# A change to a kernel

A Trainium2 kernel in raw Bass. Each change is traced through the code before it is run; then its result is given, and at the end why.

## The inputs

The reference program's inputs, by name, type and shape:

~~~text
x: float32 [4, 256, 256]
fside_BxSxS_0: float32 [4, 256, 256]
cond_512: float32 [4, 64]
L0_cond_w: float32 [256]
L0_cond_u: float32 [256]
L0_attn_W: float32 [256, 256]
L0_attn_g1: float32 [16]
L0_attn_g2: float32 [16]
L0_attn_g3: float32 [16]
L0_cond2_w: float32 [256]
L0_cond2_u: float32 [256]
L0_ffn_weight: bfloat16 [256, 256]
L0_ffn_bias: bfloat16 [256]
L1_cond_w: float32 [256]
L1_cond_u: float32 [256]
L1_attn_w_q: float32 [256, 256]
L1_attn_w_k: float32 [256, 256]
L1_attn_w_v: float32 [256, 256]
L1_attn_w_o: float32 [256, 256]
L1_cond2_w: float32 [256]
L1_cond2_u: float32 [256]
L1_ffn_w1: float32 [1024, 256]
L1_ffn_w2: float32 [256, 1024]
~~~

## The kernel

This version passes the check below. Parts that the changes do not touch are left out, as marked.

~~~python
from contextlib import ExitStack
import numpy as np
import concourse.bass as bass
from concourse import mybir
ALU = mybir.AluOpType
ACT = mybir.ActivationFunctionType
AX = mybir.AxisListType.X
F32 = mybir.dt.float32
BF16 = mybir.dt.bfloat16
F16 = mybir.dt.float16
UP = 1024.0
FP8 = mybir.dt.float8e4
P = 128
B, T, C = 4, 256, 256
HALF = C // P
TT = T // P
SEG = HALF * T
N = B * SEG
H, D = 16, 16
SLOT = 32
CH = 4
PAIRS = H // 2
LAYERS = 4
HID = 4 * C
EXP30 = float(np.exp(np.float32(30.0)))
# ... lines 26 to 29 left out
BLOCKED = -1e30
QSCALE = float(D) ** -0.5
# ... lines 32 to 43 stand in the diff
    "qkproj_done", "vproj_done", "v_ones", "rope_done", "qkp_done", "padq_done", "v1_done", "qtr_done", "qTb_done", "ktr_done",
    "kT1_done", "kTb_done", "mx_mm_done", "negmax_done", "qre_done", "qT1_done", "s1_done", "e1_done",
    "pv1_done", "rows1_done", "turned1_done", "y1_done", "ytr1_done", "yT1_done", "out1_done",
# ... lines 47 to 50 left out
def build(nc, xT_d, kT_d, vec_d, cond_d, gains_d, gcol_d, attn0_d, ffn0_d, bias0_d, attn1_d, w1_d, w2_d,
          ident_d, rope_d, out_d):
    ctx = ExitStack()
    with ctx:
        def sb(name, shape, dt=F32):
            return ctx.enter_context(nc.sbuf_tensor(name, shape, dt))
        S = {n: ctx.enter_context(nc.semaphore(n)) for n in LOADS + STEPS}
# ... lines 58 to 66 stand in the diff
        mid = sb("mid", [P, RING, 2, SEG])
        fwd = sb("fwd", [P, RING, 2, SEG])
        bwd = sb("bwd", [P, RING, 2, SEG])
# ... lines 70 to 74 left out
        fb = sb("fb", [P, B])
        dtf = sb("dtf", [P, B])
        ew = sb("ew", [P, LAYERS, HALF])
        dw = sb("dw", [P, LAYERS, HALF])
        dec = sb("dec", [P, LAYERS, B, HALF])
# ... lines 80 to 92 stand in the diff
        w8 = sb("w8", [P, HALF, C], BF16)
        w8q = sb("w8q", [P, HALF, C], FP8)
        bias8 = sb("bias8", [P, HALF], BF16)
        rope = sb("rope", [P, TT, 2, D])
        kp = sb("kp", [P, 2, 2 * TT * H, SLOT])
# ... lines 98 to 106 stand in the diff
        sq = kp[:, 0, TT * H:TT * H + TT * H // 2, :].rearrange("p a b -> p (a b)")
        ss = sb("ss", [P, TT * H])
        rs = sb("rs", [P, TT * H])
# ... lines 110 to 123 left out
        rot1 = [G[1][:, i * SEG:(i + 1) * SEG].rearrange("p (h d) -> p h d", d=D) for i in range(2)]
        rot2 = [G[1][:, (2 + i) * SEG:(3 + i) * SEG].rearrange("p (h d) -> p h d", d=D) for i in range(2)]
        w1a = G[0][:, :].rearrange("p (h n c) -> p h n c", h=HALF, n=4)
# ... lines 127 to 134 stand in the diff
        xrnd = [fwd[:, 0, i, :].rearrange("p (u c) -> p u c", u=TT) for i in range(2)]
        xqb = [mid[:, 0, i, 0:SEG // 2].bitcast(BF16).rearrange("p (u c) -> p u c", u=TT) for i in range(2)]
        xqT = [bwd[:, 0, i // 2, (i % 2) * SEG // 2:(i % 2 + 1) * SEG // 2].bitcast(BF16)
# ... lines 138 to 144 left out
        hqT = [kT[:, HID + i * HID // 2:HID + (i + 1) * HID // 2].bitcast(BF16) for i in range(2)]
        PS = ctx.enter_context(nc.psum_tensor("PS", [P, 4, 512], F32))
        PM = ctx.enter_context(nc.psum_tensor("PM", [P, 2, 512], F32))
# ... lines 148 to 157 stand in the diff
        def steps1(p, lag):
            return [n for at, n in WKV1.items() if at + lag == p]
# ... lines 160 to 163 left out
        def vt_col(buf, row):
            return vt[:, buf, row, :]
# ... lines 166 to 171 stand in the diff
        AT_K = (-13, -9, 3, 11)
        TILES = B * TT
# ... lines 174 to 192 left out
        def due(slots, p):
            return [i for i, at in enumerate(slots) if at == p]
# ... lines 195 to 198 left out
        def _(sp):
# ... lines 200 to 215 left out
            sp.wait_ge(S["scan_done"], 4 * LAYERS * B)
            sp.wait_ge(S["m_done"], LAYERS * B)
            sp.dma_start(w1f, w1_d).then_inc(S["ld_w1"], 16)
            sp.dma_start(w2f, w2_d).then_inc(S["ld_w2"], 16)
# ... lines 220 to 225 left out
        def _(pool):
            count = [0]
            def link(ins):
                count[0] += 1
                ins.then_inc(S["pool_chain"], 1)
                pool.wait_ge(S["pool_chain"], count[0])
            def wkv(n):
                l, b, r = wkv_at(n)
                pool.wait_ge(S["mv_done"], n + 1)
                pool.wait_ge(S["scan_done"], 4 * n + 2)
                nc.gpsimd.dma_start(fwd[:, r], mid[:, r], accum_op=ALU.add).then_inc(S[f"mid_added{r}"], 16)
# ... lines 237 to 253 stand in the diff
            pool.wait_ge(S["decay_exp"], 2)
            for l in range(LAYERS):
                nc.gpsimd.tensor_tensor(dec[:, l], dw[:, l, None, :].broadcast_to([P, B, HALF]),
                                        dtf[:, :, None].broadcast_to([P, B, HALF]),
                                        ALU.mult).then_inc(S["decay_ready"], 1)
# ... lines 259 to 277 stand in the diff
            for u in range(TT):
                at = D + 1 + u
                link(nc.gpsimd.memset(kp[half[1], :, TT * H + u * H:TT * H + (u + 1) * H, at:at + 1], BLOCKED))
                link(nc.gpsimd.memset(kp[half[0], :, u * H:(u + 1) * H, at:at + 1], 1.0))
            for b in range(2):
                nc.gpsimd.memset(kp[:, b, kq, D:D + 1], 0.0).then_inc(S["padq_done"], 1)
            wkv(10)
            for p in SLOTS1:
                if p + 3 in AT_QK[2:]:
                    b = AT_QK.index(p + 3)
                    pool.wait_ge(S["qre_done"], b - 1)
                    nc.gpsimd.memset(kp[:, b % 2, kq, D:D + 1], 0.0).then_inc(S["padq_done"], 1)
# ... lines 290 to 292 left out
        def _(act):
            nc.scalar.preload_act_table_set("exp_and_others")
            def tanh(s, b):
                if s == 0:
                    act.wait_ge(S[f"ld_x{b}"], 16)
                else:
                    act.wait_ge(S["x_done"], B * (s - 1) + b + 1)
                if s == 1:
                    act.wait_ge(S["proj0_done"], b + 1)
# ... lines 302 to 305 left out
                nc.scalar.activation(sg[:, seg(b)], xT[:, seg(b)], ACT.Tanh, scale=0.5).then_inc(S["tanh_done"], 1)
            def prepare(n):
                l, b, r = wkv_at(n)
                if RING <= n < RING + EARLY:
                    act.wait_ge(S["den_early"], n - RING + 1)
                elif n >= RING + EARLY:
                    act.wait_ge(S[f"mid_added{r}"], added(n - RING))
                for h in range(HALF):
                    nc.scalar.activation(mid[:, r, 0, h * T:(h + 1) * T], kT[:, seg(b, h * T, T)], ACT.Exp,
                                         bias=vec[:, 1, l, h:h + 1]).then_inc(S["prep_done"], 1)
                if n == 0:
                    act.wait_ge(S["decay_ready"], 1 + LAYERS)
                if n >= 2:
                    act.wait_ge(S["scan_done"], 4 * (n - 1))
                nc.scalar.activation(DT[n % 2][:, 0:SEG].rearrange("p (h t) -> p h t", t=T)[:, :, 1:T],
                                     dec[:, l, b, :, None].broadcast_to([P, HALF, T - 1]),
                                     ACT.Copy).then_inc(S["prep_done"], 1)
            def wkv(n):
                l, b, r = wkv_at(n)
                if n < EARLY:
                    act.wait_ge(S["den_early"], n + 1)
                else:
                    act.wait_ge(S[f"back_added{r}"], added(n))
                nc.scalar.activation(fwd[:, r, 0], fwd[:, r, 0], ACT.Ln, bias=lnmin[:]).then_inc(S["ln_done"], 1)
                act.wait_ge(S["ln_done"], n + 1)
# ... lines 331 to 337 stand in the diff
                    act.wait_ge(S["decay_exp"], 1)
                    nc.scalar.activation(dw[:], ew[:], ACT.Exp, scale=-1.0).then_inc(S["decay_exp"], 1)
                    act.wait_ge(S["cond_sum"], 1)
                    nc.scalar.activation(cth[:], csum[:], ACT.Tanh, scale=0.5).then_inc(S["cond_tanh"], 1)
                    act.wait_ge(S["decay_edge"], 2)
# ... lines 343 to 345 left out
                tanh(0, b)
            nc.scalar.preload_act_table_set("natural_log_exp_and_others")
# ... lines 348 to 359 stand in the diff
                act.wait_ge(S["pads_set"], 3)
                nc.scalar.activation(rs[:], ss[:], ACT.Ln, scale=1.0 / D, bias=epsc[:]).then_inc(S["rs0_done"], 1)
                act.wait_ge(S["rs0_done"], 2 * b + 1)
                nc.scalar.activation(rs[:], rs[:], ACT.Exp, scale=-0.5).then_inc(S["rs0_done"], 1)
            def kT_copy(b):
                act.wait_ge(S["ktr0_done"], b + 1)
                if b >= 2:
                    act.wait_ge(S["qk0_done"], PAIRS * (b - 1))
# ... lines 368 to 390 stand in the diff
                    prepare(n)
                if p < B * PAIRS:
                    act.wait_ge(S["qk0_done"], p + 1)
                    if p >= 4:
                        act.wait_ge(S["pv0_done"], (p - 4) // 2 + 1)
                    if p % 2 == 0:
                        nc.scalar.activation(E[:, p % 4], PS[:, 2 * (p % 2):2 * (p % 2) + 2, :], ACT.Exp,
                                             bias=negc[:], scale=escale[:]).then_inc(S["e0_done"], 1)
                    else:
                        q = p // 2
                        if q >= 2:
                            act.wait_ge(S["vcols_done"], q - 1)
                        for i in range(2):
# ... lines 404 to 418 stand in the diff
            tanh(1, B - 1)
            for b in range(B):
                act.wait_ge(S["ffn0_done"], b + 1)
                nc.scalar.activation(y8[:, b], PS[:, b, :], ACT.Copy, scale=sc8[:, 5:6]).then_inc(S["y8_done"], 1)
# ... lines 423 to 438 left out
            def square(t):
# ... lines 440 to 442 left out
                if t == 4:
                    act.wait_ge(S["pv1_done"], B * CH)
                nc.scalar.activation(hsq[t], hrelu[t], ACT.Square).then_inc(S["sqr_done"], 1)
            def x3_copy(b):
                act.wait_ge(S["tok_done"], b + 1)
                nc.scalar.activation(x3tok[b], PM[:, 1, :].rearrange("p (u c) -> p u c", u=TT),
                                     ACT.Copy).then_inc(S["x3_done"], 1)
            for p in SLOTS1:
# ... lines 451 to 467 left out
                if 0 <= p < B * PAIRS:
                    if p >= 4:
                        act.wait_ge(S["pv1_done"], (p - 4) // 2 + 1)
                    for i in range(2):
                        act.wait_ge(S["s1_done"], 2 * p + i + 1)
                        nc.scalar.activation(E[:, p % 4, i, 0:384], PS[:, i, 0:384], ACT.Exp,
                                             scale=QSCALE).then_inc(S["e1_done"], 1)
# ... lines 475 to 482 stand in the diff
                    nc.scalar.activation(vt[:, bb % 3, :, 0:D], PM[:, 0, :].rearrange("p (h d) -> p h d", d=D),
                                         ACT.Copy).then_inc(S["v1_done"], 1)
                for bb in due(AT_Q, p):
# ... lines 486 to 488 left out
                    nc.scalar.activation(qTb[bb % 2], PM[:].rearrange("p k (c t) -> p (k c) t", t=T),
                                         ACT.Copy).then_inc(S["qTb_done"], 1)
                for bb in due(AT_K, p):
# ... lines 492 to 496 left out
                    nc.scalar.activation(kTb[bb % 2], PM[:].rearrange("p k (c t) -> p (k c) t", t=T),
                                         ACT.Copy).then_inc(S["kTb_done"], 1)
                    nc.scalar.activation(kT1[bb % 3][:], PM[:].rearrange("p k (c t) -> p (k c) t", t=T),
                                         ACT.Copy).then_inc(S["kT1_done"], 1)
                if j == 5 and 0 <= b + 1 < B:
# ... lines 502 to 505 left out
                    nc.scalar.activation(qT1[bb % 2][:, :, :], PM[:].rearrange("p k (c t) -> p (k c) t", t=T),
                                         ACT.Copy).then_inc(S["qT1_done"], 1)
# ... lines 508 to 510 left out
        def _(dve):
            count = [0]
            def link(ins):
                count[0] += 1
                ins.then_inc(S["dve_chain"], 1)
                dve.wait_ge(S["dve_chain"], count[0])
            def gate(n):
                l, b, r = wkv_at(n)
                dve.wait_ge(S["rec_done"], n + 1)
                if n < EARLY:
                    dve.wait_ge(S["num_early"], n + 1)
                nc.vector.scalar_tensor_tensor(G[l][:, seg(b)], fwd[:, r, 0], 1e8, fwd[:, r, 1], ALU.min,
                                               ALU.mult).then_inc(S["gate_ready"], 1)
            def inputs(n):
# ... lines 525 to 554 stand in the diff
                link(nc.vector.tensor_tensor(fwd[:, r, i], fwd[:, r, i], bwd[:, r, i], ALU.add))
                dve.wait_ge(S["mv_done"], n + 1)
# ... lines 557 to 563 stand in the diff
                for n in steps(p, 2):
                    for i in range(2):
                        behind(n, i)
            def gated(s, b):
                dve.wait_ge(S["tanh_done"], B * s + b + 1)
# ... lines 569 to 582 stand in the diff
                                                         rs[:, :, None].broadcast_to([P, TT * H, D]),
                                                         ALU.mult, ALU.mult)
                ins.then_inc(S["k0_done"], 1)
            def low_parts(b):
                dve.wait_ge(S["kT0_done"], 2 * b + 2)
                rows = PM[:].rearrange("p k (c t) -> p (k c) t", t=T)
                nc.vector.scalar_tensor_tensor(khl[b % 2], khigh[b % 2], gcol[:, 2:3], rows, ALU.mult,
                                               ALU.add).then_inc(S["qT0_done"], 1)
                nc.vector.scalar_tensor_tensor(qlow[b % 2], rows, gq[:], qhigh[b % 2], ALU.mult,
                                               ALU.subtract).then_inc(S["qT0_done"], 1)
            def residual(done, n, s, b):
                dve.wait_ge(S[done], n)
                nc.vector.tensor_tensor(xT[:, seg(b)], PM[:, 1, :], xT[:, seg(b)], ALU.add).then_inc(S["x_done"], 1)
            dve.wait_ge(S["ld_cond"], 16)
            nc.vector.tensor_reduce(csum[:], cond[:], AX, ALU.add).then_inc(S["cond_sum"], 1)
# ... lines 598 to 608 left out
            dve.wait_ge(S["cond_sum"], 1)
            link(nc.vector.tensor_tensor(gg, gains[:, 0], gains[:, 1], ALU.mult))
            link(nc.vector.tensor_reduce(gmax[:], gg, AX, ALU.max, apply_absolute_value=True))
            link(nc.vector.tensor_scalar(gmax[:], gmax[:], 1e-30, None, ALU.max))
            nc.vector.tensor_scalar(negc[:], gmax[:], -(D ** 0.5), None, ALU.mult)
# ... lines 614 to 634 stand in the diff
                b, c = divmod(q, CH)
                dve.wait_ge(S["sums_done"], q + 1)
# ... lines 637 to 660 stand in the diff
                link(nc.vector.tensor_reduce(pm[:, b:b + 1], sg[:, seg(b)], AX, ALU.max, apply_absolute_value=True))
            def weight8():
# ... lines 663 to 665 left out
                link(nc.vector.reciprocal(sc8[:, 6:7], sc8[:, 2:3]))
                nc.vector.tensor_scalar(w8q[:], w8[:], sc8[:, 6:7], None, ALU.mult,
# ... lines 668 to 675 stand in the diff
                    gated_max(p - B * PAIRS - 5)
                if 1 <= p <= B * PAIRS and (p - 1) % 2 == 0:
# ... lines 678 to 694 stand in the diff
                    link(nc.vector.tensor_copy(identb[:], ident[:]))
# ... lines 696 to 704 left out
            for b in range(B):
                nc.vector.tensor_scalar(xq8[:, seg(b)], sg[:, seg(b)], sc8[:, 7:8], None,
                                        ALU.mult, saturate=False).then_inc(S["xq8_done"], 1)
            for b in range(B):
# ... lines 709 to 712 left out
                nc.vector.tensor_tensor(xT[:, seg(b)], xT[:, seg(b)], y8[:, b], ALU.add).then_inc(S["x_done"], 1)
                if 1 <= b <= 2:
                    gated(2, b - 1)
            def rotary(b, u):
# ... lines 717 to 722 left out
                rows, hd = 2 * H, D // 2
# ... lines 724 to 726 left out
                nc.vector.tensor_tensor(rot2[u][:, :, hd:D], ps[:, :, 0:hd],
                                        rope[:, u, 1, None, hd:D].broadcast_to([P, rows, hd]),
                                        ALU.mult).then_inc(S["rope_done"], 1)
                dve.wait_ge(S["rope_done"], TT * b + u + 1)
                dve.wait_ge(S["padq_done"], b + 1)
                for n in range(2):
                    nc.vector.tensor_tensor(kp[:, b % 2, (n * TT + u) * H:(n * TT + u + 1) * H, 0:D],
                                            rot1[u][:, n * H:(n + 1) * H, :], rot2[u][:, n * H:(n + 1) * H, :],
                                            ALU.add).then_inc(S["qkp_done"], 1)
# ... lines 736 to 744 left out
            def heads_out(q):
# ... lines 746 to 758 stand in the diff
                dve.wait_ge(S["ld_w2"], 16)
                nc.vector.tensor_reduce(wsc[:, 1:2], w2f, AX, ALU.add,
                                        apply_absolute_value=True).then_inc(S["wabs_done"], 1)
            def weight_scale():
# ... lines 763 to 765 left out
                nc.vector.reciprocal(wsc[:, 4:6], wsc[:, 2:4]).then_inc(S["wscale_done"], 1)
# ... lines 767 to 871 left out
        def _(pe):
            def project0(b):
                pe.wait_ge(S["a_done"], b + 1)
                if b == 0:
                    pe.wait_ge(S["ld_attn0"], 16)
                else:
                    pe.wait_ge(S["qT0_done"], 2 * b)
                for u in range(TT):
                    for k in range(HALF):
                        ins = nc.tensor.matmul(PM[:, 0, u * C:(u + 1) * C], sg[:, seg(b, k * T + u * P, P)],
                                               w0[:, 0, k, :], start=(k == 0), stop=(k == HALF - 1))
                ins.then_inc(S["proj0_done"], 1)
            def turn(b, first, done, wait):
                for s, n in wait:
                    pe.wait_ge(S[s], n)
                for c in range(CH):
                    for u in range(TT):
                        src = kp[:, b % 2, first + u * H + 4 * c:first + u * H + 4 * c + 4, :]
                        at = (c % 2) * T + u * P
                        ins = nc.tensor.transpose(PM[:, c // 2, at:at + P], src.rearrange("p g s -> p (g s)"), ident[:])
                ins.then_inc(S[done], 1)
            def scores0(p):
                b, j = divmod(p, PAIRS)
                c = j // 2
                if j == 0:
                    pe.wait_ge(S["qT0_done"], 2 * b + 2)
                if p >= 2:
                    pe.wait_ge(S["e0_done"], exps(p - 1))
                for u in range(TT):
                    for i in range(2):
                        r = SLOT * (2 * (j % 2) + i)
                        for n, q in enumerate((qhigh, qlow)):
                            ins = nc.tensor.matmul(PS[:, 2 * (p % 2) + i, u * T:(u + 1) * T],
                                                   khl[b % 2][r:r + SLOT, c, u * P:(u + 1) * P],
                                                   q[b % 2][r:r + SLOT, c, :], start=(n == 0), stop=(n == 1))
                ins.then_inc(S["qk0_done"], 1)
# ... lines 908 to 918 stand in the diff
            def turn_rows(q, ready, done):
# ... lines 920 to 923 left out
                ins.then_inc(S[done], 1)
            def turn_y(b, done, wait):
                for s, n in wait:
                    pe.wait_ge(S[s], n)
                for h in range(HALF):
                    for u in range(TT):
                        ins = nc.tensor.transpose(PM[:, 1, h * T + u * P:h * T + (u + 1) * P],
                                                  ytok[:, u, h * P:(h + 1) * P], ident[:])
                ins.then_inc(S[done], 1)
            def project_out(w, ready, n, done):
                pe.wait_ge(S[ready], n)
                for o in range(HALF):
                    for k in range(HALF):
                        ins = nc.tensor.matmul(PM[:, 1, o * T:(o + 1) * T], w[:, k, o * P:(o + 1) * P], yT[:, k, :],
                                               start=(k == 0), stop=(k == HALF - 1))
                ins.then_inc(S[done], 1)
# ... lines 940 to 945 left out
            for p in range(SLOTS0):
                b, j = divmod(p, PAIRS)
# ... lines 948 to 964 stand in the diff
                    nc.tensor.matmul(PM[:, 0, 0:P], sc8[:, 0:1].broadcast_to([P, P]), ident[:],
# ... lines 966 to 1058 left out
            def token_rows(b):
# ... lines 1060 to 1066 left out
                for n, tile in enumerate((sg, xT)):
                    for u in range(TT):
                        for k in range(HALF):
                            at = u * C + k * P
                            ins = nc.tensor.transpose(PM[:, n, at:at + P], tile[:, seg(b, k * T + u * P, P)], ident[:])
                ins.then_inc(S["tok_done"], 1)
            def turn_x(b):
                pe.wait_ge(S["xqb_done"], b + 1)
                for u in range(TT):
                    for k in range(HALF):
                        at = (u * HALF + k) * P
# ... lines 1078 to 1172 left out
    both = np.stack([np.concatenate([cos, cos], 1), np.concatenate([-sin, sin], 1)], 1)
    return np.ascontiguousarray(both.reshape(TT, P, 2, D).transpose(1, 0, 2, 3).astype(np.float32))
def kernel(x, fside_BxSxS_0, cond_512, L0_cond_w, L0_cond_u, L0_attn_W, L0_attn_g1, L0_attn_g2, L0_attn_g3,
           L0_cond2_w, L0_cond2_u, L0_ffn_weight, L0_ffn_bias, L1_cond_w, L1_cond_u, L1_attn_w_q, L1_attn_w_k,
           L1_attn_w_v, L1_attn_w_o, L1_cond2_w, L1_cond2_u, L1_ffn_w1, L1_ffn_w2):
    import concourse.bacc as bacc
    from concourse.bass_utils import run_bass_kernel_spmd
# ... lines 1180 to 1196 stand in the diff
        "attn1": np.stack([_by_rows(A(w).T, HALF) for w in (L1_attn_w_q, L1_attn_w_k, L1_attn_w_v, L1_attn_w_o)], 2),
        "w1": _by_rows(A(L1_ffn_w1).T, HALF).reshape(P, -1),
# ... lines 1199 to 1209 left out
~~~

## The check

Each version is built for the chip and then run in the instruction-level simulator with its race detector on. The run must end, and the outputs must be finite and agree with the reference within bounds. A version can fail by a data race, a semaphore race, a deadlock, NaN or inf, wrong values, a read of memory that it has not written, or a refusal by the build. The simulator fills memory that was never written with NaN and refuses most reads of bytes that still belong to an earlier tile.

## Change 1, to the kernel above

~~~diff
--- before.py
+++ after.py
@@ -32,12 +32,12 @@
 LOADS = ["ld_k0", "ld_k1", "ld_k2", "ld_k3", "ld_x0", "ld_x1", "ld_x2", "ld_x3", "ld_vec", "ld_cond",
          "ld_ident", "ld_gains", "ld_gcol", "ld_attn0", "ld_ffn0", "ld_attn1", "ld_rope", "ld_w1", "ld_w2"]
 STEPS = [
-    "cond_sum", "cond_tanh", "decay_exp", "ek_raw", "ekv_done", "decay_ready", "decay_edge", "prep_done",
+    "cond_sum", "cond_tanh", "decay_exp", "ek_raw", "ekv_done", "decay_ready", "decay_edge", "prep_done", "ek_edge", "vf_done",
     "pool_chain", "dve_chain", "act_chain", "pads_set",
     "m_done", "mv_done", "scan_done", "den_early", "num_early", "mid_added0", "mid_added1", "mid_added2", "back_added0", "back_added1",
     "back_added2", "ln_done", "rec_done", "gate_ready",
     "tanh_done", "a_done", "x_done",
-    "proj0_done", "sq0_done", "ss0_done", "rs0_done", "k0_done", "v0_done", "ktr0_done", "kT0_done", "qT0_done",
+    "proj0_done", "sq0_done", "ss0_done", "rs0_done", "k0_done", "ktr0_done", "kT0_done", "qT0_done",
     "gains_done", "ln_bias","qk0_done", "e0_done", "sums_done", "pv0_done", "y0_done", "ytr0_done", "yT0_done",
     "out0_done", "vcols_done", "rows0_done", "turned0_done",
     "amax_done", "w8max_done", "w8bc_done", "w8_done", "xmax_done", "xbc_done", "xq8_done", "ffn0_done", "y8_done",
@@ -58,9 +58,9 @@
         xT = sb("xT", [P, N])
         kT = sb("kT", [P, N])
         sg = sb("sg", [P, N])
-        ek = sb("ek", [P, N])
+        ek = sb("ek", [P, N + B + 1])
         vf = sb("vf", [P, N])
-        ekv = sb("ekv", [P, N])
+        ekv = sb("ekv", [P, N + B + 1])
         G = [sb(f"G{l}", [P, N]) for l in range(LAYERS)]
         RING = 3
         DT = [sb(f"DT{i}", [P, SEG + 8]) for i in range(2)]
@@ -80,13 +80,13 @@
         ident = sb("ident", [P, P])
         identb = sb("identb", [P, P], BF16)
         ones = sb("ones", [P, P])
-        gains = sb("gains", [P, 3, D])
+        gains = sb("gains", [P, 2, D])
         gg = cond[:, 3, 0:D]
         gmax = sb("gmax", [P, 1])
         negc = sb("negc", [P, 1])
         epsc = sb("epsc", [P, 1])
         lnmin = sb("lnmin", [P, 1])
-        gcol = sb("gcol", [P, 3])
+        gcol = sb("gcol", [P, 4])
         gq = sb("gq", [P, 1])
         escale = sb("escale", [P, 1])
         w0 = sb("w0", [P, 2, HALF, C])
@@ -98,9 +98,9 @@
         TP = [sb(f"TP{i}", [P, CH, T]) for i in range(4)]
         E = sb("E", [P, 4, 2, 2 * T])
         vt = sb("vt", [P, 3, TT * H, 2 * D])
-        rsum = sb("rsum", [P, 2, 4, TT])
-        rrec = sb("rrec", [P, 4, 4, TT])
-        ytmp = sb("ytmp", [P, TT, 4, D])
+        rsum = sb("rsum", [P, 2, TT, 4])
+        rrec = sb("rrec", [P, 4, TT, 4])
+        ytmp = sb("ytmp", [P, 2, TT * 4, D])
         yc = sb("yc", [P, 2, T])
         ytok = sb("ytok", [P, TT, C])
         yT = sb("yT", [P, HALF, T])
@@ -127,8 +127,8 @@
         otile = mid[:, 2, 0, :].rearrange("p (i c) -> p i c", i=2)
         xq8 = E[:, 0, 0, :].bitcast(FP8)
         y8 = E[:, 1, :, :].rearrange("p r c -> p (r c)").bitcast(BF16).rearrange("p (b c) -> p b c", b=B)
-        w1f = ek[:, :]
-        w2f = ekv[:, :]
+        w1f = ek[:, 0:N]
+        w2f = ekv[:, 0:N]
         w1q = vf[:, 0:N // 2].bitcast(BF16)
         w2q = vf[:, N // 2:N].bitcast(BF16)
         x3tok = [G[2][:, i * SEG:(i + 1) * SEG].rearrange("p (u c) -> p u c", u=TT) for i in range(B)]
@@ -148,10 +148,12 @@
         PO = ctx.enter_context(nc.psum_tensor("PO", [P, 2, 512], F32))
         def seg(b, lo=0, n=SEG):
             return slice(b * SEG + lo, b * SEG + lo + n)
+        def padded(b, shift=0):
+            return slice(b * (SEG + 1) + 1 + shift, b * (SEG + 1) + 1 + shift + SEG)
         def wkv_at(n):
             return n // B, n % B, n % RING
-        EARLY = 2
-        WKV0 = {4 * i: EARLY + i for i in range(PAIRS)}
+        EARLY = 1
+        WKV0 = {4 * i: 2 + i for i in range(PAIRS)}
         WKV1 = {-18: 10, -12: 11, -6: 12, -2: 13, 2: 14, 5: 15}
         def steps0(p, lag):
             return [n for at, n in WKV0.items() if at + lag == p]
@@ -166,6 +168,16 @@
         def head_rows(c, g):
             return 4 * c + g
         SLOTS0 = B * PAIRS + 9
+        GATED0 = (None, 2, 7, 15)
+        PROJ0 = (None, 2, 8, 16)
+        RMS0 = (None, 3, 9, 17)
+        NORMED0 = (None, 4, 10, 18)
+        TURN0 = (None, 5, 11, 19)
+        COPY0 = (None, 6, 12, 20)
+        LOW0 = (None, 6, 13, 21)
+        TURN_Y0 = (14, 22, 30, 37)
+        PROJ_OUT0 = (15, 23, 31, 38)
+        RESIDUAL0 = (16, 24, 32, 40)
         AT_QK = (-16, -12, 0, 8)
         AT_V = (-15, -11, 1, 9)
         AT_Q = (-14, -10, 2, 10)
@@ -237,17 +249,12 @@
                 pool.wait_ge(S[f"mid_added{r}"], added(n))
                 pool.wait_ge(S["scan_done"], 4 * n + 4)
                 nc.gpsimd.dma_start(fwd[:, r], bwd[:, r], accum_op=ALU.add).then_inc(S[f"back_added{r}"], 16)
-            def v_rows(b):
-                pool.wait_ge(S["k0_done"], b + 1)
-                if b >= 2:
-                    pool.wait_ge(S["pv0_done"], CH * (b - 1))
-                nc.gpsimd.tensor_tensor(vt[:, b % 2, :, 0:D], kp[:, b % 2, 0:TT * H, 0:D],
-                                        gains[:, 2, None, :].broadcast_to([P, TT * H, D]),
-                                        ALU.mult).then_inc(S["v0_done"], 1)
             nc.gpsimd.memset(lnmin[:], 2.0 ** -60).then_inc(S["ln_bias"], 1)
             nc.gpsimd.memset(epsc[:], EPS_RMS).then_inc(S["pads_set"], 1)
             for i in range(2):
                 nc.gpsimd.memset(DT[i][:, 0:SEG + 1:T], 0.0).then_inc(S["decay_edge"], 1)
+            for tile in (ek, ekv):
+                nc.gpsimd.memset(tile[:, 0:N + B + 1:SEG + 1], 0.0).then_inc(S["ek_edge"], 1)
             pool.wait_ge(S["cond_tanh"], 1)
             nc.gpsimd.tensor_scalar(fb[:], cth[:], 0.05, 0.45, ALU.mult, ALU.add).then_inc(S["decay_ready"], 1)
             link(nc.gpsimd.tensor_scalar(dtf[:], cth[:], 0.25, 0.75, ALU.mult, ALU.add))
@@ -259,19 +266,16 @@
             nc.gpsimd.memset(kp[:, 0], 0.0).then_inc(S["pads_set"], 1)
             nc.gpsimd.memset(kp[:, 1], 0.0).then_inc(S["pads_set"], 1)
             nc.gpsimd.memset(ones[:], 1.0).then_inc(S["pads_set"], 1)
-            pool.wait_ge(S["gains_done"], 1)
-            v_rows(0)
+            nc.gpsimd.memset(vt[:, :, :, D:2 * D], 1.0).then_inc(S["v_ones"], 1)
+            for n in range(EARLY, min(WKV0.values())):
+                wkv(n)
             for p in range(B * PAIRS):
-                if p % PAIRS == 4 and p // PAIRS + 1 < B:
-                    v_rows(p // PAIRS + 1)
                 for n in steps0(p, 0):
                     wkv(n)
             pool.wait_ge(S["ktr0_done"], B)
-            pool.wait_ge(S["v0_done"], B)
             half = slice(0, P // 2), slice(P // 2, P)
             kq, kk = slice(0, TT * H), slice(TT * H, 2 * TT * H)
             pool.wait_ge(S["pv0_done"], B * CH)
-            nc.gpsimd.memset(vt[:, :, :, D:2 * D], 1.0).then_inc(S["v_ones"], 1)
             link(nc.gpsimd.memset(kp[:, 0, kk, :], 0.0))
             link(nc.gpsimd.memset(kp[:, :, kk, D:D + 1], 1.0))
             link(nc.gpsimd.memset(kp[:, :, :, D + 1:D + 1 + TT], 0.0))
@@ -331,7 +335,7 @@
                 nc.scalar.activation(fwd[:, r, 0], fwd[:, r, 0], ACT.Exp, scale=-1.0).then_inc(S["rec_done"], 1)
             for b in range(B):
                 act.wait_ge(S[f"ld_k{b}"], 16)
-                nc.scalar.activation(ek[:, seg(b)], kT[:, seg(b)], ACT.Exp).then_inc(S["ek_raw"], 1)
+                nc.scalar.activation(ek[:, padded(b)], kT[:, seg(b)], ACT.Exp).then_inc(S["ek_raw"], 1)
                 if b == 0:
                     act.wait_ge(S["ld_vec"], 16)
                     nc.scalar.activation(ew[:], vec[:, 0], ACT.Exp).then_inc(S["decay_exp"], 1)
@@ -348,12 +352,15 @@
             act.wait_ge(S["ln_bias"], 1)
             wkv(0)
             prepare(2)
-            def rms(b):
+            for b in range(1, B):
+                nc.scalar.activation(vf[:, seg(b)], kT[:, seg(b)], ACT.Copy, scale=fb[:, b:b + 1]).then_inc(S["vf_done"], 1)
+            def square0(b):
                 act.wait_ge(S["proj0_done"], b + 1)
                 if b >= 1:
                     act.wait_ge(S["ss0_done"], b)
                 act.wait_ge(S["pads_set"], 2)
                 nc.scalar.activation(sq, PM[:, 0, :], ACT.Square).then_inc(S["sq0_done"], 1)
+            def rms(b):
                 act.wait_ge(S["ss0_done"], b + 1)
                 if b >= 1:
                     act.wait_ge(S["k0_done"], b)
@@ -368,23 +375,25 @@
                 rows = PM[:].rearrange("p k (c t) -> p (k c) t", t=T)
                 nc.scalar.activation(khigh[b % 2], rows, ACT.Copy).then_inc(S["kT0_done"], 1)
                 nc.scalar.activation(qhigh[b % 2], rows, ACT.Copy, scale=gq[:]).then_inc(S["kT0_done"], 1)
-            def yT_copy(b, turned, used, done):
+            def yT_copy(b, turned, used, done, scale=1.0):
                 act.wait_ge(S[turned], b + 1)
                 if b >= 1:
                     act.wait_ge(S[used], b)
                 nc.scalar.activation(yT[:], PM[:, 1, :].rearrange("p (h t) -> p h t", h=HALF),
-                                     ACT.Copy).then_inc(S[done], 1)
+                                     ACT.Copy, scale=scale).then_inc(S[done], 1)
             def rows_copy(q, ready, used, done):
                 act.wait_ge(S[ready], q + 1)
                 if q >= 2:
                     act.wait_ge(S[used], q - 1)
                 nc.scalar.activation(yc[:, q % 2], PO[:, q % 2, 0:T], ACT.Copy).then_inc(S[done], 1)
+            square0(0)
             rms(0)
-            wkv(1)
             act.wait_ge(S["gains_done"], 1)
             kT_copy(0)
             for p in range(SLOTS0):
                 b, j = divmod(p, PAIRS)
+                if p == 2:
+                    wkv(1)
                 for n in steps0(p, 6):
                     wkv(n)
                 for n in steps0(p, -1):
@@ -404,15 +413,17 @@
                             for v in range(TT):
                                 nc.scalar.activation(E[:, p % 4, i, v * T:(v + 1) * T], PS[:, 2 + i, v * T:(v + 1) * T],
                                                      ACT.Exp, bias=negc[:], scale=escale[:],
-                                                     accum_out=rsum[:, q % 2, 2 + i, v:v + 1]).then_inc(S["e0_done"], 1)
+                                                     accum_out=rsum[:, q % 2, v, 2 + i:3 + i]).then_inc(S["e0_done"], 1)
                 if p % 2 == 0 and 0 <= p // 2 - 2 < B * CH:
                     rows_copy(p // 2 - 2, "pv0_done", "turned0_done", "rows0_done")
-                if j == 2 and b + 1 < B:
-                    rms(b + 1)
-                if j == 5 and b + 1 < B:
-                    kT_copy(b + 1)
-                if j == 7 and 1 <= b <= B:
-                    yT_copy(b - 1, "ytr0_done", "out0_done", "yT0_done")
+                for bb in due(RMS0, p):
+                    square0(bb)
+                for bb in due(NORMED0, p):
+                    rms(bb)
+                for bb in due(COPY0, p):
+                    kT_copy(bb)
+                for bb in due(PROJ_OUT0, p):
+                    yT_copy(bb, "ytr0_done", "out0_done", "yT0_done", gcol[:, 3:4])
                 if p == B * PAIRS + 3:
                     for bb in range(B - 1):
                         tanh(1, bb)
@@ -475,8 +486,6 @@
                 if p % 2 == 0 and 0 <= p // 2 - 2 < B * CH:
                     rows_copy(p // 2 - 2, "pv1_done", "turned1_done", "rows1_done")
                 for bb in due(AT_V, p):
-                    if bb == 0:
-                        act.wait_ge(S["pv0_done"], B * CH)
                     act.wait_ge(S["vproj_done"], bb + 1)
                     if bb >= 3:
                         act.wait_ge(S["pv1_done"], CH * (bb - 2))
@@ -525,30 +534,34 @@
                 l, b, r = wkv_at(n)
                 if l == 0:
                     dve.wait_ge(S["ek_raw"], b + 1)
-                    dve.wait_ge(S["decay_ready"], 1)
-                    link(nc.vector.tensor_scalar(vf[:, seg(b)], kT[:, seg(b)], fb[:, b:b + 1], None, ALU.mult))
-                    link(nc.vector.tensor_scalar(ek[:, seg(b)], ek[:, seg(b)], EXP30, None, ALU.min))
-                    nc.vector.tensor_tensor(ekv[:, seg(b)], ek[:, seg(b)], vf[:, seg(b)],
+                    if b == 0:
+                        dve.wait_ge(S["decay_ready"], 1)
+                        link(nc.vector.tensor_scalar(vf[:, seg(b)], kT[:, seg(b)], fb[:, b:b + 1], None, ALU.mult))
+                    else:
+                        dve.wait_ge(S["vf_done"], b)
+                    link(nc.vector.tensor_scalar(ek[:, padded(b)], ek[:, padded(b)], EXP30, None, ALU.min))
+                    nc.vector.tensor_tensor(ekv[:, padded(b)], ek[:, padded(b)], vf[:, seg(b)],
                                             ALU.mult).then_inc(S["ekv_done"], 1)
                 dve.wait_ge(S["prep_done"], 3 * (n + 1))
-                nc.vector.scalar_tensor_tensor(mid[:, r, 0], mid[:, r, 0], EXP30, ek[:, seg(b)], ALU.min,
-                                               ALU.subtract).then_inc(S["m_done"], 1)
+                nc.vector.tensor_scalar(mid[:, r, 0], mid[:, r, 0], EXP30, None, ALU.min).then_inc(S["m_done"], 1)
                 dve.wait_ge(S["m_done"], n + 1)
                 nc.vector.tensor_tensor(mid[:, r, 1], mid[:, r, 0], vf[:, seg(b)], ALU.mult).then_inc(S["mv_done"], 1)
+                if n == 0:
+                    dve.wait_ge(S["ek_edge"], 2)
                 if n >= RING:
                     dve.wait_ge(S["gate_ready"], n + 1 - RING)
                 dve.wait_ge(S["ekv_done"], b + 1)
             def ahead(n, i):
                 l, b, r = wkv_at(n)
                 src = (ek, ekv)[i]
-                nc.vector.tensor_tensor_scan(fwd[:, r, i], DT[n % 2][:, 0:SEG], src[:, seg(b)], 0.0, ALU.mult,
-                                             ALU.add).then_inc(S["scan_done"], 1)
+                nc.vector.tensor_tensor_scan(fwd[:, r, i], src[:, padded(b, -1)], DT[n % 2][:, 0:SEG], 0.0, ALU.add,
+                                             ALU.mult).then_inc(S["scan_done"], 1)
             def behind(n, i):
                 l, b, r = wkv_at(n)
                 src = (ek, ekv)[i]
-                nc.vector.tensor_tensor_scan(bwd[:, r, i][:, ::-1], DT[n % 2][:, 1:SEG + 1][:, ::-1],
-                                             src[:, seg(b)][:, ::-1], 0.0, ALU.mult,
-                                             ALU.add).then_inc(S["scan_done"], 1)
+                nc.vector.tensor_tensor_scan(bwd[:, r, i][:, ::-1], src[:, padded(b, 1)][:, ::-1],
+                                             DT[n % 2][:, 1:SEG + 1][:, ::-1], 0.0, ALU.add,
+                                             ALU.mult).then_inc(S["scan_done"], 1)
             def summed(n, i, done):
                 r = n % RING
                 dve.wait_ge(S["scan_done"], 4 * n + 2 + 2 * i)
@@ -557,7 +570,8 @@
                 nc.vector.tensor_tensor(fwd[:, r, i], fwd[:, r, i], mid[:, r, i], ALU.add).then_inc(S[done], 1)
             def wkv(steps, p):
                 for n in steps(p, 0):
-                    inputs(n)
+                    if n != 2:
+                        inputs(n)
                 for n in steps(p, 1):
                     for i in range(2):
                         ahead(n, i)
@@ -569,14 +583,15 @@
                 dve.wait_ge(S["gate_ready"], B * s + b + 1)
                 nc.vector.scalar_tensor_tensor(sg[:, seg(b)], sg[:, seg(b)], 1.0, G[s][:, seg(b)], ALU.add,
                                                ALU.mult).then_inc(S["a_done"], 1)
-            def normed(b):
+            def squares(b):
                 dve.wait_ge(S["sq0_done"], b + 1)
                 nc.vector.tensor_reduce(ss[:], sq.rearrange("p (h d) -> p h d", d=D), AX, ALU.add).then_inc(S["ss0_done"], 1)
+            def normed(b):
                 dve.wait_ge(S["rs0_done"], 2 * b + 2)
                 dve.wait_ge(S["pads_set"], 3)
                 if b >= 2:
                     dve.wait_ge(S["ktr0_done"], b - 1)
-                    dve.wait_ge(S["v0_done"], b - 1)
+                    dve.wait_ge(S["pv0_done"], CH * (b - 1))
                 for n in range(2):
                     ins = nc.vector.scalar_tensor_tensor(kp[:, b % 2, 0:TT * H, n * D:(n + 1) * D],
                                                          PM[:, 0, :].rearrange("p (h d) -> p h d", d=D), UP,
@@ -614,21 +629,20 @@
             nc.vector.tensor_scalar(escale[:], gmax[:], D ** -0.5 / UP ** 2, None, ALU.mult)
             link(nc.vector.reciprocal(gq[:], gmax[:]))
             link(nc.vector.tensor_scalar(gq[:], gq[:], gcol[:, 0:1], gcol[:, 1:2], ALU.mult, ALU.mult))
-            nc.vector.tensor_scalar(gains[:, 2], gains[:, 2], 1 / UP, None, ALU.mult).then_inc(S["gains_done"], 1)
+            nc.vector.tensor_scalar(gcol[:, 3:4], gcol[:, 3:4], 1 / UP, None, ALU.mult).then_inc(S["gains_done"], 1)
             inputs(1)
-            ahead(1, 0)
+            for i in range(2):
+                ahead(1, i)
+            squares(0)
             behind(1, 0)
             normed(0)
-            summed(1, 0, "den_early")
-            ahead(1, 1)
             behind(1, 1)
+            inputs(2)
             low_parts(0)
-            summed(1, 1, "num_early")
-            gate(1)
             def sums(p):
                 q = p // 2
                 dve.wait_ge(S["e0_done"], exps(p + 1))
-                ins = nc.vector.tensor_reduce(rsum[:, q % 2, 0:2, :],
+                ins = nc.vector.tensor_reduce(rsum[:, q % 2, :, 0:2].rearrange("p v i -> p i v"),
                                               E[:, p % 4].rearrange("p i (v t) -> p i v t", v=TT), AX, ALU.add)
                 ins.then_inc(S["sums_done"], 1)
             def v_over_sums(q):
@@ -637,24 +651,28 @@
                 dve.wait_ge(S["e0_done"], exps(2 * q + 2))
                 link(nc.vector.reciprocal(rrec[:, q % 4], rsum[:, q % 2]))
                 if c == 0:
-                    dve.wait_ge(S["v0_done"], b + 1)
-                rows = vt[:, b % 2].rearrange("p (v h) e -> p v h e", v=TT)[:, :, 4 * c:4 * c + 4, :]
+                    dve.wait_ge(S["ktr0_done"], b + 1)
+                rows = kp[:, b % 2, 0:TT * H].rearrange("p (v h) e -> p v h e", v=TT)[:, :, 4 * c:4 * c + 4, :]
                 nc.vector.tensor_tensor(rows[:, :, :, D:2 * D], rows[:, :, :, 0:D],
-                                        rrec[:, q % 4].rearrange("p g v -> p v g")[:, :, :, None]
-                                        .broadcast_to([P, TT, 4, D]), ALU.mult).then_inc(S["vcols_done"], 1)
+                                        rrec[:, q % 4, :, :, None].broadcast_to([P, TT, 4, D]),
+                                        ALU.mult).then_inc(S["vcols_done"], 1)
             def group_out(q):
                 b, c = divmod(q, CH)
-                rows = PO[:, q % 2, T:2 * T].rearrange("p (u g e) -> p u g e", u=TT, g=4)
+                rows = PO[:, :, T:2 * T].rearrange("p n (a e) -> p n a e", e=2 * D)
                 dve.wait_ge(S["turned0_done"], q + 1)
-                if q >= 1:
-                    dve.wait_ge(S["y0_done"], q)
+                if q >= 2:
+                    dve.wait_ge(S["y0_done"], q // 2)
                 link(nc.vector.tensor_tensor(ytmp[:], rows[:, :, :, 0:D],
-                                             rrec[:, q % 4].rearrange("p g u -> p u g")[:, :, :, None]
-                                             .broadcast_to([P, TT, 4, D]), ALU.mult))
-                if b >= 1 and c == 0:
+                                             rrec[:, (q - 1) % 4:(q - 1) % 4 + 2].rearrange("p n u g -> p n (u g)")[:, :, :, None]
+                                             .broadcast_to([P, 2, TT * 4, D]), ALU.mult))
+                if b >= 1 and c == 1:
                     dve.wait_ge(S["ytr0_done"], b)
-                nc.vector.tensor_tensor(ytok[:, :, c * 64:(c + 1) * 64].rearrange("p u (g d) -> p u g d", g=4),
-                                        rows[:, :, :, D:2 * D], ytmp[:], ALU.add).then_inc(S["y0_done"], 1)
+                for n in range(2):
+                    at = (c - 1 + n) * 4 * D
+                    ins = nc.vector.tensor_tensor(ytok[:, :, at:at + 4 * D].rearrange("p u (g d) -> p u g d", g=4),
+                                                  rows[:, n, :, D:2 * D].rearrange("p (u g) d -> p u g d", u=TT),
+                                                  ytmp[:, n].rearrange("p (u g) d -> p u g d", u=TT), ALU.add)
+                ins.then_inc(S["y0_done"], 1)
             def gated_max(b):
                 gated(1, b)
                 dve.wait_ge(S["a_done"], B + b + 1)
@@ -668,8 +686,8 @@
                                         saturate=False).then_inc(S["w8_done"], 1)
             for p in range(SLOTS0):
                 b, j = divmod(p, PAIRS)
-                if j == 6 and b + 1 < B:
-                    low_parts(b + 1)
+                for bb in due(LOW0, p):
+                    low_parts(bb)
                 if p == (B - 1) * PAIRS + 1:
                     weight8()
                 if B * PAIRS + 5 <= p < 2 * B + B * PAIRS:
@@ -678,17 +696,21 @@
                     sums(p - 1)
                 if p % 2 == 0 and 0 <= p // 2 - 1 < B * CH:
                     v_over_sums(p // 2 - 1)
-                if p % 2 == 0 and 0 <= p // 2 - 3 < B * CH:
+                if p % 4 == 0 and 1 <= p // 2 - 3 < B * CH:
                     group_out(p // 2 - 3)
-                if j == 0 and b + 1 < B:
-                    gated(0, b + 1)
-                if j == 2 and b + 1 < B:
-                    normed(b + 1)
-                if j == 0 and b >= 2:
-                    residual("out0_done", b - 1, 0, b - 2)
+                if p == 2:
+                    gate(1)
                 for n in steps0(p, 7):
                     gate(n)
+                for bb in due(GATED0, p):
+                    gated(0, bb)
+                for bb in due(RESIDUAL0, p):
+                    residual("out0_done", bb + 1, 0, bb)
                 wkv(steps0, p)
+                for bb in due(RMS0, p):
+                    squares(bb)
+                for bb in due(NORMED0, p):
+                    normed(bb)
                 if p == 2:
                     dve.wait_ge(S["ld_ffn0"], 32)
                     dve.wait_ge(S["ld_ident"], 16)
@@ -746,13 +768,13 @@
                 b, c = divmod(q, CH)
                 rows = PO[:, q % 2, T:2 * T].rearrange("p (u g e) -> p u g e", u=TT, g=4)
                 dve.wait_ge(S["turned1_done"], q + 1)
-                link(nc.vector.reciprocal(rrec[:, q % 4].rearrange("p g u -> p u g"), rows[:, :, :, D]))
+                link(nc.vector.reciprocal(rrec[:, q % 4], rows[:, :, :, D]))
                 if b >= 1 and c == 0:
                     dve.wait_ge(S["ytr1_done"], b)
                 nc.vector.tensor_tensor(ytok[:, :, c * 64:(c + 1) * 64].rearrange("p u (g d) -> p u g d", g=4),
                                         rows[:, :, :, 0:D],
-                                        rrec[:, q % 4].rearrange("p g u -> p u g")[:, :, :, None]
-                                        .broadcast_to([P, TT, 4, D]), ALU.mult).then_inc(S["y1_done"], 1)
+                                        rrec[:, q % 4, :, :, None].broadcast_to([P, TT, 4, D]),
+                                        ALU.mult).then_inc(S["y1_done"], 1)
             def weight_abs():
                 dve.wait_ge(S["ld_w1"], 16)
                 link(nc.vector.tensor_reduce(wsc[:, 0:1], w1f, AX, ALU.add, apply_absolute_value=True))
@@ -908,11 +930,9 @@
             def values0(q):
                 b, c = divmod(q, CH)
                 pe.wait_ge(S["vcols_done"], q + 1)
-                if q >= 2:
-                    pe.wait_ge(S["y0_done"], q - 1)
                 for v in range(TT):
                     for g in range(4):
-                        ins = nc.tensor.matmul(PO[SLOT * g:SLOT * (g + 1), q % 2, 0:T], vt[:, b % 2, v * H + 4 * c + g, :],
+                        ins = nc.tensor.matmul(PO[SLOT * g:SLOT * (g + 1), q % 2, 0:T], kp[:, b % 2, v * H + 4 * c + g, :],
                                                E[:, (2 * q + g // 2) % 4, g % 2, v * T:(v + 1) * T],
                                                start=(v == 0), stop=(v == TT - 1))
                 ins.then_inc(S["pv0_done"], 1)
@@ -948,17 +968,19 @@
                 if p < B * PAIRS:
                     scores0(p)
                 if p % 2 == 1 and 0 <= (p - 5) // 2 < B * CH:
+                    if p >= 9:
+                        pe.wait_ge(S["y0_done"], ((p - 5) // 2) // 2)
                     turn_rows((p - 5) // 2, "rows0_done", "turned0_done")
                 if p % 2 == 1 and 0 <= (p - 3) // 2 < B * CH:
                     values0((p - 3) // 2)
-                if j == 1 and b + 1 < B:
-                    project0(b + 1)
-                if j == 4 and b + 1 < B:
-                    turn(b + 1, 0, "ktr0_done", [("k0_done", b + 2)] + ([("x_done", b - 1)] if b >= 2 else []))
-                if j == 6 and 1 <= b <= B:
-                    turn_y(b - 1, "ytr0_done", [("y0_done", CH * b), ("qT0_done", 2 * min(b + 2, B))])
-                if j == 7 and 1 <= b <= B:
-                    project_out(w0[:, 1], "yT0_done", b, "out0_done")
+                for bb in due(PROJ0, p):
+                    project0(bb)
+                for bb in due(TURN0, p):
+                    turn(bb, 0, "ktr0_done", [("k0_done", bb + 1)] + ([("x_done", bb - 2)] if bb >= 3 else []))
+                for bb in due(TURN_Y0, p):
+                    turn_y(bb, "ytr0_done", [("y0_done", 2 * (bb + 1)), ("qT0_done", 2 * min(bb + 3, B))])
+                for bb in due(PROJ_OUT0, p):
+                    project_out(w0[:, 1], "yT0_done", bb + 1, "out0_done")
                 if p == (B - 1) * PAIRS:
                     pe.wait_ge(S["qT0_done"], 2 * B)
                     pe.wait_ge(S["w8max_done"], 1)
@@ -1180,17 +1202,18 @@
     A = np.asarray
     vec = np.stack([A(v) for v in (L0_cond_w, L0_cond2_w, L1_cond_w, L1_cond2_w,
                                    L0_cond_u, L0_cond2_u, L1_cond_u, L1_cond2_u)])
-    gcol = np.zeros((4, 2, D, 3), np.float32)
+    gcol = np.zeros((4, 2, D, 4), np.float32)
     gcol[..., 0] = A(L0_attn_g1)
     gcol[..., 1] = A(L0_attn_g2)
     gcol[:, 1, :, 2] = -1.0
+    gcol[..., 3] = A(L0_attn_g3)
     data = {
         "xT": _channel_major(A(x)),
         "kT": _channel_major(A(fside_BxSxS_0)),
         "vec": vec.reshape(2, LAYERS, HALF, P).transpose(3, 0, 1, 2),
         "cond": A(cond_512),
-        "gains": np.stack([A(L0_attn_g1), A(L0_attn_g2), A(L0_attn_g3)]),
-        "gcol": gcol.reshape(P, 3),
+        "gains": np.stack([A(L0_attn_g1), A(L0_attn_g2)]),
+        "gcol": gcol.reshape(P, 4),
         "attn0": np.stack([_by_rows(A(L0_attn_W).T, HALF), _by_rows(A(L0_attn_W), HALF)], 1),
         "ffn0": _by_rows(A(L0_ffn_weight).T, HALF),
         "bias0": A(L0_ffn_bias).reshape(HALF, P).T,
~~~

### Trace

1. The diff in order.
 - STEPS: adds `ek_edge` and `vf_done`, drops `v0_done`.
 - `ek`, `ekv`: B+1 = 5 more columns each. `gains` goes 3 to 2 rows and `gcol` 3 to 4 columns. `rsum`, `rrec` have their last axes swapped; `ytmp` doubles. `w1f`, `w2f` become slices 0:N.
 - `padded()` is added, EARLY goes 2 to 1, and WKV0 keeps starting at n=2. Slot tables GATED0 to RESIDUAL0 are added.
 - Pool: `v_rows` goes, edge memsets come, the `vt` ones move earlier, and `wkv(1)` runs before the loop.
 - ACT: padded `ek`, `vf` for b≥1, `square0` split from `rms`, `wkv(1)` at p=2, new accumulator address, scale on `yT_copy`.
 - DVE: `mid` loses its subtraction, both scans are re-formed, `v_over_sums` writes `kp`, `group_out` takes two groups.
 - PE: `values0` reads `kp` and loses its `y0_done` wait, which now stands before `turn_rows`.
 - Host: `gcol` gains g3.

2. Edges. SEG+1 = 513. `padded(0)` is 1:513, `padded(1)` is 514:1026, `padded(3)` is 1540:2052. The memset over `0:N+B+1:SEG+1` hits 0, 513, 1026, 1539, 2052, exactly the gaps. `padded(3, 1)` ends at 2053 = N+5, in bounds. DVE waits `ek_edge` 2 before its first scan. The pads are covered.

3. `vf`. ACT reads `fb` for b=1..3. Its `prepare(0)` already waited `decay_ready` 1+LAYERS. DVE waits `vf_done` b. Closed.

4. Scan algebra. With the scan as (data0 op0 state) op1 data1, the old forward scan is F[t] = DT[t]·F[t-1] + ek[t] and the old backward one also includes ek[t]. The Trainium skill does not say this operand order. Old total: 2·ek[t] + (min(m) − ek[t]) + off-diagonals = ek[t] + m + off-diagonals. New forward: (ek[t-1] + state)·DT[t], which excludes ek[t]; new backward excludes it too. `mid` is now min(m) alone. New total: m + off-diagonals. The off-diagonals agree (d^|t-s|), and DT zeros at 0, T, 2T reset both. On this reading one ek[t] is missing from the denominator and one ekv[t] from the numerator. Neither the Pool accumulations nor `summed` add it back. That is a value suspicion, met only when outputs are compared.

5. Early WKV. DVE does `inputs(1)`, both aheads, both behinds, so `scan_done` reaches 8. Pool `wkv(1)` needs 6 and then 8. ACT `wkv(1)` at p=2 waits for `back_added1`; DVE `gate(1)` at p=2 waits for `rec_done` 2. `inputs(2)` needs `prep_done` 9, supplied by `prepare(2)`, issued before `square0(0)`. `inputs(3)` at p=4 needs `gate_ready` 1. No cycle. The body of `added` is left out.

6. Projection chain for b=1: gated p=2, PE project p=2, squares p=3, rms and normed p=4, turn p=5, copy and low parts p=6. Scores for b=1 start at p=8. For b=2, `normed` at p=10 waits `pv0_done` 4 from `values0(3)` at PE p=9, which needs `y0_done` 1 from DVE p=8. For b=3, p=18 waits 8 from PE p=17, whose `turn_rows` needs `y0_done` 3 from DVE p=16. No deadlock.

7. `kp` as the value matrix. Does `v_over_sums` overwrite D:2D before the transposes read it? It waits `ktr0_done` b+1 at c=0, and that follows `k0_done` b+1. `normed(b+2)` waits for both `ktr0_done` and `pv0_done`. The g3/UP factor moves to `yT_copy`; partition mod 16 is d in both `gcol` and the channels, and ACT has waited `gains_done`. Closed.

8. Sums. ACT writes `rsum[:, q%2, v, 2+i]`, DVE writes 0:2 through a [p,i,v] view, and the reciprocal copies the matching [TT,4] shape. For q=1 `group_out` reads `rrec` 0:2; for q=3 it reads 2:4. `v_over_sums(4)`, which writes slot 0, is at p=10, after `group_out(1)` at p=8, whose read is linked. Closed.

9. PO bytes. `group_out` runs at p=8,12,...,36 with q=1,3,...,15. `turn_rows(q)` at p=2q+5 waits `y0_done` ≥ q//2: q=2 needs 1, q=3 needs 1, q=4 needs 2, q=15 needs 7. Columns T:2T are not overwritten before the pair is read. The byte hazard is closed.

10. PO banks. PO[:, q%2] is one 2 KiB bank holding both the values half 0:T and the turned half T:2T. At PE p=7 the order is `turn_rows(1)`, then `values0(2)`. `values0(2)` waits only `vcols_done` 3, from DVE p=6, and writes bank 0 on all four quadrants. `group_out(1)` at DVE p=8 waits `turned0_done` 2, then reads `PO[:, :, T:2 * T]`, bank 0 included, on all partitions. Is there an edge between them?
 - DVE done before PE starts: PE's first `y0_done` wait is at p=9, after `values0(2)`. No.
 - PE done before DVE starts: this needs something implying `pv0_done` 3. `v_over_sums(3)`, ahead of `group_out(1)`, waits for exponentials through p=7. For p=7 ACT waits `pv0_done` (7-4)//2+1 = 2. ACT `rows_copy(1)` at p=6 waits 2. The first wait for 3 is ACT at p=8. No.

11. The removed wait supplied that edge: `values0(q)` had waited `y0_done` q-1, the reader of the same bank two groups earlier. Middle trip now: PE p=11 waits `y0_done` 1, turns q=3 and writes bank 0 in `values0(4)`, while `group_out(3)` at DVE p=12 reads both banks. Last such trip: `values0(14)` at p=31 beside `group_out(13)` at p=32. ACT `rows_copy(2)` can likewise read bank 0 beside `group_out(1)`. Odd q is protected by the wait before `turn_rows(q-1)`; even q is not.

12. The Trainium skill's PSUM page says that TensorE writing and VectorE reading one bank and quadrant at once collide even at disjoint columns, and that guarding must be by bank and quadrant, not by address. The exposure may be real in time too: `turned0_done` 2 does not cover the eight fp32 matmuls that PE goes on to.

13. Weighing. Space growth is small; engine operands remain legal. Two faults stand: the unordered bank accesses of steps 10 and 11, met from p=7/8 on and repeated for every even group, and the missing ek[t] of step 4, which shows only in the final comparison. The bank conflict would be reported during simulation, ahead of wrong values. The forecast is a data race on PO bank 0 between `values0(2)` and `group_out(1)`.

Verdict before the run: it fails with a data race (chance of passing: 17 in 100).

### Result

The version failed with a data race.

~~~text
PsumBankConflict: PSUM bank conflict (core 0): DVE READ(PO) and the earlier PE WRITE(PO) both use PSUM bank 6, partitions 0-31, and nothing orders them: the earlier instruction is PE instruction #113 and engine DVE is only synchronized with PE instructions through #108.
Prior Instruction I-2189 :  PE Matmult out=[dt.float32@PO_set:[[1024, 32], [1, 256]]] in=[dt.float32@E_set+256:[[4096, 128], [1, 256]], dt.float32@kp_set+768:[[4096, 128], [1, 32]]] start_tensor_calc=False stop_tensor_calc=True tile_size=(128, 32) tile_position=(0, 0) 
Current Instruction I-1175 : DVE TensorTensor wait:S[turned0_done]>=2 out=[dt.float32@ytmp_set:[[256, 128], [1, 256]]] in=[dt.float32@PO_set+256:[[1024, 128], [512, 2], [32, 8], [1, 16]], dt.float32@rrec_set:[[32, 128], [1, 16], [0, 16]]] op=AluOpType.mult  update:S[dve_chain]++1
~~~

## Trying a fix

Steps 10 and 11: the PE Matmult is `values0(2)` in bank 6, the first PO bank; the DVE TensorTensor is `group_out(1)`, ordered only through PE #108 by `turned0_done` 2, not #113. Step 4's missing `ek` is a second fault and is mended too.

~~~diff
--- before.py
+++ after.py
@@ -544,5 +544,6 @@
                                             ALU.mult).then_inc(S["ekv_done"], 1)
                 dve.wait_ge(S["prep_done"], 3 * (n + 1))
-                nc.vector.tensor_scalar(mid[:, r, 0], mid[:, r, 0], EXP30, None, ALU.min).then_inc(S["m_done"], 1)
+                nc.vector.scalar_tensor_tensor(mid[:, r, 0], mid[:, r, 0], EXP30, ek[:, padded(b)], ALU.min,
+                                               ALU.add).then_inc(S["m_done"], 1)
                 dve.wait_ge(S["m_done"], n + 1)
                 nc.vector.tensor_tensor(mid[:, r, 1], mid[:, r, 0], vf[:, seg(b)], ALU.mult).then_inc(S["mv_done"], 1)
@@ -931,4 +932,6 @@
                 b, c = divmod(q, CH)
                 pe.wait_ge(S["vcols_done"], q + 1)
+                if q >= 2:
+                    pe.wait_ge(S["y0_done"], q // 2)
                 for v in range(TT):
                     for g in range(4):
~~~

Each `values0(q)` with even q now follows `group_out(q - 1)`, and `rows_copy(q)` follows it in turn. No cycle arises: `group_out(q - 1)` needs exponentials through slot 2q+3, which need only `pv0_done` q. Adding `ek` to `mid` restores the old total in both sums. `m_done` already holds back the `w1f` load. The remaining risk is another fault of the large reschedule, such as the left-out `added`, hidden behind the first. Chance of passing: 70 in 100.

The patched version passed the check.

The run confirms that the two hunks together pass; it was not run on a chip. The `y0_done` hunk cures the fault and gives up the overlap of `values0(q)` with `group_out(q - 1)`; the older wait before `turn_rows` becomes redundant. "Each `values0(q)` with even q" starts at q=2, and "need only `pv0_done` q" omits `qk0_done` 2q+4 and `vcols_done` q. The `ek` hunk, not tested alone, gives up the plain minimum.

## Why change 1 failed

The deciding rule is in the message and in the Trainium skill's PSUM page: accesses of two different engines are kept apart by bank and quadrant. That page says a TensorE write meeting a VectorE read there raises `PSUM_COLLISION` even at disjoint columns and mostly returns wrong data, so on a chip the result would be at risk whenever the two overlap (not run). The starting kernel read one bank, `PO[:, q % 2, T:2 * T]`, and `values0(q)` waited for `y0_done` q-1.

The trace in hindsight. The forecast was right. Step 10 decided it: it showed that the first wait for `pv0_done` 3 is ACT's at p=8. Step 11 named the removed wait. Both hold. Step 3 rests on the left-out call of `prepare(0)`, step 5 on the left-out body of `added` and the left-out scans of n=0, and step 4 on an assumed scan operand order. The failing run stopped before the comparison that would show the missing ek[t]. The patched version adds `ek[:, padded(b)]` to `mid`, so on step 4's reading the diagonal term is back. That it passed agrees with step 4, but the ordered version without that term was not run.

To carry over. When a PSUM reader is widened from one bank to two, or a wait is moved from one writer of a bank to another, check every access by another engine to each bank and quadrant read, ACT reads and disjoint columns included.
